# A change to a kernel

A Trainium2 kernel in raw Bass. Each change is traced through the code before it is run; then its result is given, and at the end why.

## The inputs

From the reference program:

~~~python
kernel_name = 'mk_hybrid_d1_jaxref_r8_f1d7cb'
~~~

The reference program's inputs, by name, type and shape:

~~~text
L0_attn_a_hidden_states: float32 [1, 2048, 256]
L0_attn_a_Wq: float32 [256, 384]
L0_attn_a_Wk: float32 [256, 384]
L0_attn_a_Wv: float32 [256, 384]
L0_attn_a_Wa: float32 [256, 6]
L0_attn_a_Wb: float32 [256, 6]
L0_attn_a_Wg: float32 [256, 384]
L0_attn_a_Wo: float32 [384, 256]
L0_attn_a_conv_q: float32 [384, 4]
L0_attn_a_conv_k: float32 [384, 4]
L0_attn_a_conv_v: float32 [384, 4]
L0_attn_a_rms_w: float32 [64]
L0_attn_b_Wq: float32 [256, 256]
L0_attn_b_Wkv: float32 [256, 64]
L0_attn_b_Wk: float32 [64, 256]
L0_attn_b_Wv: float32 [64, 256]
L0_attn_b_Wo: float32 [256, 256]
L0_ffn_gate_up_proj: float32 [8, 352, 256]
L0_ffn_down_proj: float32 [8, 256, 176]
L0_ffn_router_w: float32 [8, 256]
~~~

## The kernel

This version passes the check below. Parts that the changes do not touch are left out, as marked.

~~~python
from contextlib import ExitStack
import numpy as np
import concourse.bass as bass
from concourse import mybir
P = 128
F32 = mybir.dt.float32
F32R = mybir.dt.float32r
BF16 = mybir.dt.bfloat16
I32 = mybir.dt.int32
U32 = mybir.dt.uint32
ALU = mybir.AluOpType
ACT = mybir.ActivationFunctionType
AX = mybir.AxisListType
T, D = 2048, 256
KD = D // P
CH = 512
NCH = T // CH
TPC = CH // P
PAD = 4
EPS = 1e-5
HA, HV, TAPS = 6, 64, 4
UNITS = 2
VT, GT = 4, 3
# ... lines 24 to 34 left out
def now(it, k=1, n=1):
    return (it + 1) * n + k
def before(it, k=1, n=1):
    return it * n + k
def build(nc, t, out, stop=4):
    ctx = ExitStack()
    with ctx:
        def sb(name, shape, dt=F32):
            return ctx.enter_context(nc.sbuf_tensor(name, shape, dt))
        def sem(name):
            return ctx.enter_context(nc.semaphore(name))
# ... lines 46 to 50 left out
        xTh = sb("xTh", [P, KD, PAD + T], F32R)
        xTl = sb("xTl", [P, KD, PAD + T], F32R)
# ... lines 53 to 59 left out
        bank = [ctx.enter_context(nc.psum_tensor(f"bank{i}", [P, 2, CH], F32)) for i in range(4)]
        psY = bank[3]
        yT = psY[:].rearrange("p a b -> p (a b)")
        consts_in = early_sem("consts_in")
        x_chunk = [sem(f"x_chunk{c}") for c in range(NCH)]
        def xcols(it, t0=0, n=TPC):
            return x[:, bass.ds(it * (TPC * D) + t0 * D, n * D)]
# ... lines 67 to 73 left out
                self.mv_ready = early_sem(f"mv{ph}")
                self.vareps_ready = early_sem(f"vareps{ph}")
                self.rstd_ready = early_sem(f"rstd{ph}")
                self.xn_ready = early_sem(f"xn{ph}")
                self.xT_ready = early_sem(f"xT{ph}")
                self.xh_ready = early_sem(f"xh{ph}")
                self.xl_ready = early_sem(f"xl{ph}")
# ... lines 81 to 87 stand in the diff
                dve.wait_ge(tl.x_new, now(it + tl.turn0))
            for i in range(TPC):
                dve.bn_stats(stats[:, i, :], xcols(it, i, 1)).then_inc(tl.stat_ready, 1)
# ... lines 91 to 96 stand in the diff
            for i in range(TPC):
                dve.tensor_scalar(xn[:, it * TPC + i, :], xcols(it, i, 1), meanvar[:, i, 0:1], rstd[:, i:i + 1],
                                  ALU.subtract, ALU.mult).then_inc(tl.xn_ready, 1)
        def tail_split_dve(dve, tl, it):
            dve.wait_ge(tl.xh_ready, now(it + tl.turn0))
            dve.tensor_tensor(xTl[:, :, bass.ds(it * CH + tl.base, CH)], psY[:],
                              xTh[:, :, bass.ds(it * CH + tl.base, CH)].bitcast(F32),
                              ALU.subtract).then_inc(tl.xl_ready, 1)
        def tail_pool(pool, tl, it):
            pool.wait_ge(tl.mv_ready, now(it + tl.turn0, TPC, TPC))
            pool.wait_ge(tl.xn_ready, before(it + tl.turn0, TPC, TPC))
            pool.tensor_scalar(vareps[:], meanvar[:, :, 1], EPS, None, ALU.add).then_inc(tl.vareps_ready, 1)
            pool.wait_ge(tl.vareps_ready, now(it + tl.turn0))
            pool.tensor_tensor(rstd[:], vareps[:], minus_half[:, 0:TPC], ALU.pow).then_inc(tl.rstd_ready, 1)
        def tail_pe(pe, tl, it):
            pe.wait_ge(tl.xn_ready, now(it + tl.turn0, TPC, TPC))
            for k in range(KD):
                for i in range(TPC):
                    last = pe.transpose(psY[:, k, i * P:(i + 1) * P], xn[:, it * TPC + i, k * P:(k + 1) * P], ident[:])
            last.then_inc(tl.xT_ready, 1)
        def tail_act(act, tl, it):
            act.wait_ge(tl.xT_ready, now(it + tl.turn0))
            act.activation(xTh[:, :, bass.ds(it * CH + tl.base, CH)], psY[:], ACT.Copy).then_inc(tl.xh_ready, 1)
        t0 = Tail(0, base=PAD)
        zero_pad = early_sem("zero_pad")
        half_set = early_sem("half_set")
        padf = sb("padf", [P, KD * PAD])
        wts, wts_load, wts_clear, wts_prepare = expert_weights(nc, ctx, t, sem)
        rec_ctx, prep = ExitStack(), ExitStack()
        rec_wts, rec_load, rec_split_dve, rec_split_pool = recurrence_weights(nc, rec_ctx, prep, t, early_sem)
        with nc.Block() as block:
            @block.sync
            def _(sp):
                sp.dma_start(ident[:], t["ident"]).then_inc(consts_in, 16)
                for c in range(NCH):
# ... lines 132 to 137 left out
            def _(pool):
                credit(pool, (t0.rstd_ready, 1), (t0.vareps_ready, 1))
                pool.memset(minus_half[:], -0.5).then_inc(half_set, 1)
                pool.wait_ge(half_set, 1)
                for it in range(0, NCH):
                    tail_pool(pool, t0, it)
                rec_split_pool(pool)
            @block.vector
            def _(dve):
                credit(dve, (t0.stat_ready, TPC), (t0.mv_ready, TPC), (t0.xn_ready, TPC), (t0.xl_ready, 1))
                wts_clear(dve)
                dve.memset(padf[:], 0.0).then_inc(zero_pad, 1)
                dve.wait_ge(zero_pad, 1)
                for w in (xTh, xTl):
                    dve.tensor_copy(w[:, :, 0:PAD], padf[:].rearrange("p (k c) -> p k c", k=KD))\
                       .then_inc(zero_pad, 1)
# ... lines 154 to 160 stand in the diff
                wts_prepare(dve)
            @block.tensor
            def _(pe):
                credit(pe, (t0.xT_ready, 1))
                pe.wait_ge(consts_in, 16)
                for it in range(0, NCH):
                    pe.wait_ge(t0.xl_ready, before(it))
                    tail_pe(pe, t0, it)
            @block.scalar
            def _(act):
                credit(act, (t0.xh_ready, 1))
                for it in range(0, NCH):
                    tail_act(act, t0, it)
# ... lines 174 to 180 stand in the diff
        ffn_sems = {}
        stored = sem("stored")
        if stop > 1:
            experts(nc, wts, x, xn, xTh, xTl, stats, meanvar, vareps, rstd, minus_half, bank, sem, ffn_sems, ident, last=False)
        if stop > 2:
            attention(nc, t, x, xTh, xTl, xn, stats, meanvar, vareps, rstd, minus_half, bank, sem, ident)
        if stop > 3:
            experts(nc, wts, x, xn, xTh, xTl, stats, meanvar, vareps, rstd, minus_half, bank, sem, ffn_sems, ident, last=True,
# ... lines 189 to 191 left out
def recurrence_weights(nc, ctx, prep, t, sem):
    def sb(name, shape, dt=F32):
        return ctx.enter_context(nc.sbuf_tensor(name, shape, dt))
    wfh, wfl = sb("wfh", [P, KD, TAPS, 2 * P], F32R), sb("wfl", [P, KD, TAPS, 2 * P], F32R)
    wvh, wvl = sb("wvh", [P, KD, VT * P], F32R), sb("wvl", [P, KD, VT * P], F32R)
    wgh, wgl = sb("wgh", [P, KD, GT * P], F32R), sb("wgl", [P, KD, GT * P], F32R)
    woh, wol = sb("woh", [P, GT, D], F32R), sb("wol", [P, GT, D], F32R)
    wabh, wabl = sb("wabh", [P, KD, 2 * HA], F32R), sb("wabl", [P, KD, 2 * HA], F32R)
    sel = sb("sel", [2 * HA, 4, P], F32R)
    selr = sb("selr", [8, 2, P], F32R)
    headsum = sb("headsum", [P, 2, 8])
    convv = sb("convv", [P, VT, TAPS])
    rmsw = sb("rmsw", [P, GT])
    sscale = sb("sscale", [P, 2])
    def pb(name, shape, dt=F32):
        return prep.enter_context(nc.sbuf_tensor(name, shape, dt))
    wq_raw, wk_raw = pb("wq_raw", [P, KD, 2 * P]), pb("wk_raw", [P, KD, 2 * P])
    cq_raw, ck_raw = pb("cq_raw", [P, TAPS, 2 * P]), pb("ck_raw", [P, TAPS, 2 * P])
    freq = pb("freq", [P, 2 * P])
    wv_raw, wg_raw = pb("wv_raw", [P, KD, VT * P]), pb("wg_raw", [P, KD, GT * P])
    wo_raw, wab_raw = pb("wo_raw", [P, GT, D]), pb("wab_raw", [P, KD, 2 * HA])
    sel_raw, selr_raw = pb("sel_raw", [2 * HA, 4, P]), pb("selr_raw", [8, 2, P])
    kq, qq = pb("kq", [P, KD, TAPS, 2 * P]), pb("qq", [P, KD, TAPS, 2 * P])
# ... lines 215 to 217 left out
    loads = [(wk_raw[:], t["wk"].rearrange("(k p) m -> p k m", p=P)),
             (ck_raw[:], t["ck"].rearrange("(o j) m -> o j m", o=1).broadcast_to([P, TAPS, 2 * P])),
             (freq[:], t["freq"].broadcast_to([P, 2 * P])),
             (wq_raw[:], t["wq"].rearrange("(k p) m -> p k m", p=P)),
             (cq_raw[:], t["cq"].rearrange("(o j) m -> o j m", o=1).broadcast_to([P, TAPS, 2 * P])),
# ... lines 223 to 226 left out
             (sel_raw[:], t["sel"]), (selr_raw[:], t["selr"]),
             (headsum[:], t["headsum"]), (convv[:], t["convv"]), (rmsw[:], t["rmsw"]),
             (sscale[:], t["sscale"])]
    def load(sp):
        for dst, src in loads:
            sp.dma_start(dst, src).then_inc(a_in, 16)
    def split_dve(dve):
# ... lines 234 to 240 left out
        link(dve.tensor_tensor(ck_raw[:], ck_raw[:], freq[:].unsqueeze(1).broadcast_to([P, TAPS, 2 * P]), ALU.mult))
        for k in range(KD):
            link(dve.tensor_tensor(kq[:, k], ck_raw[:], wk_raw[:, k].unsqueeze(1).broadcast_to([P, TAPS, 2 * P]), ALU.mult))
        link(dve.tensor_copy(sel[:], sel_raw[:]))
        link(dve.tensor_copy(selr[:], selr_raw[:]))
        for h, l, raw in ((wvh, wvl, wv_raw), (wabh, wabl, wab_raw)):
# ... lines 247 to 249 left out
        link(dve.tensor_tensor(qq[:, KD - 1], cq_raw[:], wq_raw[:, KD - 1].unsqueeze(1).broadcast_to([P, TAPS, 2 * P]), ALU.mult))
        dve.wait_ge(prep_pool, KD)
        link(dve.tensor_tensor(kq[:], kq[:], qq[:], ALU.subtract))
        link(dve.tensor_copy(wfh[:], kq[:]))
        link(dve.tensor_tensor(wfl[:], kq[:], wfh[:].bitcast(F32), ALU.subtract))
    def split_pool(pool):
# ... lines 256 to 260 left out
            pool.wait_ge(prep_pool, n)
        pool.wait_ge(a_in, 16 * len(loads))
        link(pool.tensor_tensor(cq_raw[:], cq_raw[:], freq[:].unsqueeze(1).broadcast_to([P, TAPS, 2 * P]), ALU.mult))
        for k in range(KD - 1):
            link(pool.tensor_tensor(qq[:, k], cq_raw[:], wq_raw[:, k].unsqueeze(1).broadcast_to([P, TAPS, 2 * P]), ALU.mult))
        for h, l, raw in ((wgh, wgl, wg_raw), (woh, wol, wo_raw)):
            link(pool.tensor_copy(h[:], raw[:]))
# ... lines 268 to 274 stand in the diff
        def sb(name, shape, dt=F32):
            return ctx.enter_context(nc.sbuf_tensor(name, shape, dt))
        sem = osem
        whole = sb("whole", [P, 2, CH])
        angle = sb("angle", [P, 2, CH])
        vraw = sb("vraw", [P, VT, PAD + CH])
        vconv = sb("vconv", [P, VT, CH])
        w = sb("w", [P, GT, CH])
        o = sb("o", [P, GT, CH])
        gate = sb("gate", [P, GT, CH])
        sq = sb("sq", [P, GT, CH])
        oh, ol = sb("oh", [P, GT, CH], F32R), sb("ol", [P, GT, CH], F32R)
        carry = sb("carry", [P, GT])
        sg = sb("sg", [2 * HA, CH])
        sgh, sgl = sb("sgh", [2 * HA, CH], F32R), sb("sgl", [2 * HA, CH], F32R)
        ms = sb("ms", [P, TPC * HA])
        rms = sb("rms", [P, TPC * HA])
        rmsh, rmsl = sb("rmsh", [HA, CH], F32R), sb("rmsl", [HA, CH], F32R)
        psF, psV, psB = bank[0], bank[1], bank[2]
        f_ready = sem("f_ready")
        ab_ready = sem("ab_ready")
        vg_ready = sem("vg_ready")
        beta_ready = sem("beta_ready")
# ... lines 298 to 301 left out
        sg_ready = sem("sg_ready")
        vg_out = sem("vg_out")
# ... lines 304 to 309 left out
        sgl_ready = sem("sgl_ready")
        whole_ready = sem("whole_ready")
        angle_ready = sem("angle_ready")
        tap_done = sem("tap_done")
        halo_done = sem("halo_done")
        rot_done = sem("rot_done")
# ... lines 316 to 319 left out
        rms_ready = sem("rms_ready")
        rh_ready = sem("rh_ready")
        rl_ready = sem("rl_ready")
        o2_ready = sem("o2_ready")
        oh_ready = sem("oh_ready")
        ol_ready = sem("ol_ready")
        NVG = VT + GT
        NTAP = VT * TAPS
        NROT = 8
        with nc.Block() as block:
            @block.tensor
# ... lines 331 to 347 stand in the diff
                        cols = bass.ds(it * CH + PAD, CH)
                        for wt, xx in ((wh, xTh), (wl, xTh), (wh, xTl)):
                            last = pe.matmul(dst, wt[:, k, c0:c1], xx[:, k, cols],
                                             start=n == 0, stop=n == 3 * KD - 1)
                            n += 1
                    return last
                def value_or_gate(it, i):
                    pe.wait_ge(vg_out, now(it, i - 1, NVG))
                    if i == 0:
                        pe.wait_ge(angle_ready, now(it))
                    if i < VT:
                        mm = project(it, psV[:, i % 2], wvh, wvl, i * P, (i + 1) * P)
# ... lines 360 to 387 stand in the diff
                            last = pe.matmul(psB[:, 0, i * HA:(i + 1) * HA], sq[:, g, i * P:(i + 1) * P],
# ... lines 389 to 403 stand in the diff
                        n = 0
                        for g in range(GT):
                            for oo, ww in ((oh, woh), (ol, woh), (oh, wol)):
                                last = pe.matmul(yT[:, i * D:(i + 1) * D], oo[:, g, i * P:(i + 1) * P], ww[:, g],
# ... lines 408 to 437 stand in the diff
                    act.activation(whole[:], whole[:], ACT.Sin, bias=sscale[:, 1:2], scale=-TWO_PI)\
# ... lines 439 to 459 stand in the diff
                for it in range(0, NCH):
                    pool.wait_ge(ms_ready, now(it))
                    pool.wait_ge(rT_ready, before(it))
                    pool.tensor_tensor(rms[:], ms[:], minus_half[:, 0:TPC * HA], ALU.pow).then_inc(rms_ready, 1)
                    tail_pool(pool, tl, it)
            @block.vector
            def _(dve):
                credit(dve, (sgh_ready, 1), (sgl_ready, 1), (whole_ready, 1), (angle_ready, 1), (tap_done, NTAP),
                       (halo_done, 1), (rot_done, NROT), (scan_done, GT), (carry_done, 1), (gated, 1), (ms_ready, 1),
                       (rh_ready, 1), (rl_ready, 1), (o2_ready, GT), (oh_ready, 1), (ol_ready, 1), (tl.x_new, 1),
                       (tl.stat_ready, TPC), (tl.mv_ready, TPC), (tl.xn_ready, TPC), (tl.xl_ready, 1))
                dve.memset(vraw[:, :, 0:PAD], 0.0).then_inc(zeroed, 1)
                dve.memset(carry[:], 0.0).then_inc(zeroed, 1)
                dve.wait_ge(zeroed, 2)
                def start(it):
                    dve.wait_ge(f_ready, now(it))
# ... lines 476 to 499 stand in the diff
                    dve.tensor_tensor(o[:, 0:2], vconv[:, 0:2], cos01, ALU.mult).then_inc(rot_done, 1)
                    dve.tensor_tensor(o[:, 2], vconv[:, 2], whole[:, 1], ALU.mult).then_inc(rot_done, 1)
# ... lines 502 to 507 stand in the diff
                    dve.wait_ge(rot_done, now(it, 7, NROT))
                    dve.wait_ge(beta_ready, now(it))
# ... lines 510 to 515 stand in the diff
                    for g in range(GT):
                        dve.tensor_tensor_scan(o[:, g], psF[:, g // 2], w[:, g], carry[:, g:g + 1],
                                               ALU.mult, ALU.add).then_inc(scan_done, 1)
                    dve.wait_ge(scan_done, now(it, GT, GT))
# ... lines 520 to 534 stand in the diff
                        dve.scalar_tensor_tensor(sq[:, g], gate[:, g], rmsw[:, g:g + 1], psF[:, g // 2],
                                                 ALU.mult, ALU.mult).then_inc(o2_ready, 1)
                    dve.wait_ge(o2_ready, now(it, GT, GT))
                    dve.wait_ge(tl.y_ready, before(it + tl.turn0))
# ... lines 539 to 552 stand in the diff
    w = {"gu": sb("f_wgu", [P, KD, NE * 2 * FH]), "d": t["wd"],
         "rh": sb("f_wrh", [P, KD, NE], F32R), "rl": sb("f_wrl", [P, KD, NE], F32R),
         "lower": sb("f_lower", [P, NE * NE]), "tri": sb("f_tri", [P, P], BF16), "ones": sb("f_ones", [P, P], BF16),
         "tile": sb("f_tile", [1, SLOT_TILES])}
    small_in, w_in, prep, filled = sem("f_small_in"), sem("f_w_in"), sem("f_prep"), sem("f_filled")
    xs = [nc.dram_tensor(f"xs{h}", (SLOT_TILES * P, D), F32, kind="Internal").ap() for h in range(2)]
    ys = [nc.dram_tensor(f"ys{h}", (SLOT_TILES * P, D), F32, kind="Internal").ap() for h in range(2)]
# ... lines 560 to 582 left out
def experts(nc, wts, x, xn, xTh, xTl, stats, meanvar, vareps, rstd, minus_half, bank, osem, sems, ident, last, out=None, stored=None):
    w, w_in, filled, xs, ys = wts
    NT, TH = SLOT_TILES, T // P // 2
# ... lines 586 to 589 left out
    turn = int(last)
    ctx = ExitStack()
# ... lines 592 to 595 left out
    with ctx:
        def sb(name, shape, dt=F32):
            return ctx.enter_context(nc.sbuf_tensor(f"f{turn + 1}_{name}", shape, dt))
# ... lines 599 to 608 left out
        cnt, tiles_e, ends, adj, before_e = (sb(n, [P, NE]) for n in ("cnt", "tiles", "ends", "adj", "before"))
# ... lines 610 to 626 left out
        psG, psH, psY = bank[0], bank[1], bank[2]
        psX, psZ = bank[3][:, 0], bank[3][:, 1]
# ... lines 629 to 656 left out
        with nc.Block() as block:
            @block.sync
            def _(sp):
# ... lines 660 to 671 left out
                for s in range(-3, STEPS):
# ... lines 673 to 676 left out
                    if last and s - 1 in AT:
# ... lines 678 to 680 left out
                if last:
                    sp.wait_ge(stored, 16 * NU)
            @block.gpsimd
            def _(pool):
                def scatter(h):
                    pool.wait_ge(filled, 32)
                    pool.wait_ge(route, routed(h, SLOTS_KNOWN))
                    for i in range(TH):
                        for c in range(2):
                            pool.indirect_dma_start(xs[h], bass.IndirectOffsetOnAxis(slots[:, h, c, i:i + 1], 0),
                                                    xn[:, h * TH + i], None).then_inc(sent[h], 16)
                def gather(c):
# ... lines 693 to 698 left out
                    for e in range(2):
                        pool.indirect_dma_start(back[:, n % GB, e], None, ys[h],
                                                bass.IndirectOffsetOnAxis(slots[:, h, e, i:i + 1], 0)).then_inc(got[n % GB], 16)
                def deviation(c):
                    pool.wait_ge(mv_done, c + 1)
                    pool.tensor_scalar(vareps[:, 0:1], meanvar[:, 0, 1:2], EPS, None, ALU.add).then_inc(ve_done, 1)
# ... lines 705 to 709 left out
                for c in range(NU):
                    if c % TH == 0:
                        for ahead in range(GB - 1):
                            gather(c + ahead)
                    if c % TH + GB - 1 < TH:
                        gather(c + GB - 1)
                    if not last:
                        deviation(c)
            @block.tensor
            def _(pe):
                def logits(h):
                    if h == 0 and last:
                        pe.wait_ge(y_done, tiles(0))
                    for i in range(TH):
                        cols = slice((h * TH + i) * P, (h * TH + i + 1) * P)
                        n = 0
                        for k in range(KD):
                            for xx, ww in ((xTh, "rh"), (xTh, "rl"), (xTl, "rh")):
                                mm = pe.matmul(psY[:, h, i * NE:(i + 1) * NE], xx[:, k, cols], w[ww][:, k],
# ... lines 729 to 731 left out
                def ranks(h):
                    pe.wait_ge(route, routed(h, 9))
                    m = both[:].rearrange("p e i -> p (e i)")
                    for n, ww in enumerate(("tri", "ones")):
                        mm = pe.matmul(psY[:, h, (1 + n) * NE * TH:(2 + n) * NE * TH], w[ww][:], m, start=True, stop=True)
# ... lines 737 to 744 left out
                def gate_up(j):
# ... lines 746 to 753 left out
                    for k in range(KD):
                        mm = pe.matmul(psG[:, g % 2, 0:2 * FH], xt[:, g % 2, k * P:(k + 1) * P], w["gu"][:, k, bass.ds(e, 2 * FH)],
# ... lines 756 to 764 left out
                def down(j):
# ... lines 766 to 773 left out
                    pe.matmul(psY[:, g % 2, 0:D], hT0[:, g % 2], wd0[:, bass.ds(e, D)], start=True, stop=False)
                    pe.matmul(psY[:, g % 2, 0:D], hT1[:, g % 2], wd1[:, bass.ds(e, D)], start=False, stop=True)\
# ... lines 776 to 787 left out
                for s in range(STEPS):
# ... lines 789 to 796 left out
                    if not last and s - 1 in AT:
                        unit_transposed(AT[s - 1])
            @block.scalar
            def _(act):
                def x_out(j):
# ... lines 802 to 805 left out
                    act.activation(xt[:, g % 2], psX[:, 0:D], ACT.Copy).then_inc(xt_done, 1)
# ... lines 807 to 812 left out
                def y_copy(j):
# ... lines 814 to 817 left out
                    act.activation(yout[:, g % YB], psY[:, g % 2, 0:D], ACT.Copy).then_inc(y_done, 1)
                def unit_high(c):
                    act.wait_ge(xT_done, c + 1)
                    act.activation(xTh[:, :, c * P:(c + 1) * P], psZ[:, 0:D].rearrange("p (k c) -> p k c", k=KD), ACT.Copy)\
# ... lines 822 to 826 left out
                for s in range(STEPS):
# ... lines 828 to 833 left out
                    if not last and s - 1 in AT:
                        unit_high(AT[s - 1])
            @block.vector
            def _(dve):
                def routing(h):
# ... lines 839 to 851 left out
                    step(dve.tensor_copy(L[:], psY[:, h, 0:TH * NE].rearrange("p (t e) -> p t e", e=NE)))
                    step(dve.tensor_tensor(c1, by_j, by_e, ALU.is_ge))
                    step(dve.tensor_tensor(cmp1[:], cmp1[:], low, ALU.mult))
                    step(dve.tensor_tensor(c2, by_j, by_e, ALU.is_gt))
                    step(dve.tensor_tensor(cmp1[:], cmp1[:], cmp2[:], ALU.max))
                    step(dve.tensor_reduce(rank[:], c1, AX.X, ALU.add))
# ... lines 858 to 861 left out
                    pre, total = psY[:, h, NE * TH:2 * NE * TH], psY[:, h, 2 * NE * TH:3 * NE * TH]
                    step(dve.tensor_copy(tot[:], total))
                    step(dve.tensor_reduce(cnt[:], tot[:].rearrange("p (e i) -> p e i", e=NE), AX.X, ALU.add))
                    step(dve.tensor_scalar(tiles_e[:], cnt[:], P / 2 - 0.5, 1.0 / P, ALU.add, ALU.mult))
                    step(dve.tensor_scalar(tiles_e[:], tiles_e[:], MAGIC, -MAGIC, ALU.add, ALU.add))
                    step(dve.tensor_tensor_scan(ends[:], ones8[:, 0:NE], tiles_e[:], 0.0, ALU.mult, ALU.add))
                    step(dve.tensor_tensor(past[:], w["tile"][:].unsqueeze(2).broadcast_to([1, NT, NE]),
                                           ends[0:1].unsqueeze(1).broadcast_to([1, NT, NE]), ALU.is_ge))
                    step(dve.tensor_reduce(eidf[:], past[:], AX.X, ALU.add))
                    step(dve.tensor_scalar(eid_gu[:, h], eidf[:], NE - 1.0, 2.0 * FH, ALU.min, ALU.mult))
# ... lines 872 to 895 left out
                def hidden(j):
# ... lines 897 to 900 left out
                    dve.tensor_tensor(hid[:, g % 2], act_g[:, g % 2], psG[:, g % 2, FH:2 * FH], ALU.mult).then_inc(hid_done, 1)
# ... lines 902 to 928 left out
                def unit_low(c):
                    dve.wait_ge(xh_done, c + 1)
                    dve.tensor_tensor(xTl[:, :, c * P:(c + 1) * P], psZ[:, 0:D].rearrange("p (k c) -> p k c", k=KD),
                                      xTh[:, :, c * P:(c + 1) * P].bitcast(F32), ALU.subtract).then_inc(xl_done, 1)
# ... lines 933 to 946 left out
def host_inputs(a):
# ... lines 948 to 956 left out
    sel = np.zeros((2 * HA, 4, P), np.float32)
# ... lines 958 to 992 left out
def attention(nc, t, x, xTh, xTl, xn, stats, meanvar, vareps, rstd, minus_half, bank, sem, ident):
# ... lines 994 to 1002 left out
    ctx = ExitStack()
    with ctx:
        def sb(name, shape, dt=F32):
            return ctx.enter_context(nc.sbuf_tensor("b_" + name, shape, dt))
# ... lines 1007 to 1040 left out
        psY, psX = bank[3][:, 0], bank[3][:, 1]
# ... lines 1042 to 1086 left out
        with nc.Block() as block:
            @block.sync
            def _(sp):
# ... lines 1090 to 1094 left out
                def stack_q(hc):
# ... lines 1096 to 1100 left out
                    for half in range(2):
                        for blk, src in enumerate((qh, ql, qh)):
                            rows = slice(64 * half + HD * blk, 64 * half + HD * blk + HD)
                            sp.dma_start(QS[rows, :, ring2(hc)].bitcast(F32),
                                         src[64 * half:64 * half + 64].bitcast(F32)).then_inc(q_in[hc % 2], 16)
                def stack_k(hc):
# ... lines 1107 to 1111 left out
                    for half in range(2):
                        for blk, src in enumerate((kh, kh, kl)):
                            rows = slice(64 * half + HD * blk, 64 * half + HD * blk + HD)
                            sp.dma_start(KS[rows, :, ring2(hc)].bitcast(F32),
                                         src[64 * half:64 * half + 64].bitcast(F32)).then_inc(k_in[hc % 2], 16)
# ... lines 1117 to 1140 left out
            def _(pool):
# ... lines 1142 to 1155 left out
                def rstd_of(b):
                    pool.wait_ge(mv_done, b + 1)
                    pool.tensor_scalar(vareps[:, 0:1], meanvar[:, 0, 1:2], EPS, None, ALU.add).then_inc(ve_done, 1)
# ... lines 1159 to 1177 left out
            def _(pe):
                def project(dst, name, c0, c1, hc):
                    n = 0
                    for k in range(KD):
                        for w, xx in ((wh, xTh), (wl, xTh), (wh, xTl)):
                            mm = pe.matmul(dst, w[name][:, k, c0:c1], xx[:, k, hc * 2 * P:(hc + 1) * 2 * P],
                                           start=n == 0, stop=n == 3 * KD - 1)
                            n += 1
                    return mm
                def task(what, hc):
                    if what == "lat":
# ... lines 1189 to 1194 left out
                        project(psJ[0:LAT, 0:2 * P], "bkv", 0, LAT, hc).then_inc(lat_ready, 1)
# ... lines 1196 to 1346 left out
                def project_out(b):
                    pe.wait_ge(ol_done, b + 1)
                    if b == 0:
                        pe.wait_ge(wl_done, 5)
                    n = 0
                    for k in range(KD):
                        for oo, w in ((oTh, wh), (oTl, wh), (oTh, wl)):
                            mm = pe.matmul(psY[:, D:2 * D], oo[:, k], w["bo"][:, k], start=n == 0, stop=n == 3 * KD - 1)
                            n += 1
                    mm.then_inc(y_ready, 1)
# ... lines 1357 to 1403 left out
            def _(act):
                def task(what, hc):
                    if what == "lat":
# ... lines 1407 to 1409 left out
                        act.activation(lath[:], psJ[0:LAT, 0:2 * P], ACT.Copy).then_inc(lath_done, 1)
                    elif what == "q":
# ... lines 1412 to 1414 left out
                        act.activation(qh[:].rearrange("p k c -> p (k c)"), psJ, ACT.Copy).then_inc(qh_done, 1)
                    elif what == "k":
# ... lines 1417 to 1419 left out
                        act.activation(kh[:].rearrange("p k c -> p (k c)"), psJ, ACT.Copy).then_inc(kh_done, 1)
                    else:
# ... lines 1422 to 1427 left out
                        act.activation(V[:, r:r + 2, :, 0:HD],
                                       psJ.rearrange("p (j h d) -> p j h d", j=2, d=HD), ACT.Copy).then_inc(v_done, 1)
# ... lines 1430 to 1444 left out
                def values_out(b):
                    act.wait_ge(pv_done, quad(b, NQUAD))
                    if b > 0:
                        act.wait_ge(o_ready, b)
                    act.activation(OT[:], psO, ACT.Copy).then_inc(ot_done, 1)
                def max_out(n):
# ... lines 1451 to 1453 left out
                    act.activation(nmT[:, n % 2], psJ[0:HB, 0:P], ACT.Copy).then_inc(nmt_done, 1)
                def out_high(b):
# ... lines 1456 to 1458 left out
                    act.activation(oTh[:].rearrange("p k c -> p (k c)"), psY[:, 0:D], ACT.Copy).then_inc(oh_done, 1)
# ... lines 1460 to 1463 left out
                for i, n in enumerate(shapes):
                    act.wait_ge(w_in[n], 16)
                    act.activation(wh[n][:], raw[n], ACT.Copy).then_inc(wh_done, 1)
# ... lines 1467 to 1488 left out
            def _(dve):
# ... lines 1490 to 1509 left out
                def maxima_persist(n):
                    if n >= 2:
                        dve.wait_ge(mt_ready, n - 1)
                    if n == 0:
                        dve.wait_ge(m_done, quad(0, NQUAD))
                        dve.tensor_scalar(nm[:, 0], m[:].rearrange("p h s -> p (h s)"), -1.0, None, ALU.mult).then_inc(nm_done, 1)
# ... lines 1516 to 1521 left out
                    dve.scalar_tensor_tensor(nm[:, n % 2], m[:].rearrange("p h s -> p (h s)"), -1.0,
                                             mp[:].rearrange("p h s -> p (h s)"), ALU.mult, ALU.min).then_inc(nm_done, 1)
                def normalize(b):
# ... lines 1525 to 1529 left out
                    dve.tensor_tensor(on[:].rearrange("p (h d) -> p h d", d=HD), o_heads[:, :, 0:HD],
                                      rinv[:].unsqueeze(2).broadcast_to([P, HB, HD]), ALU.mult).then_inc(on_done, 1)
# ... lines 1532 to 1535 left out
                def add_and_stats(b):
                    dve.wait_ge(y_ready, b + 1)
                    dve.tensor_tensor(xblk(b), psY[:, D:2 * D], xblk(b), ALU.add).then_inc(x_new, 1)
# ... lines 1539 to 1550 left out
                def tail_low(b):
                    dve.wait_ge(xh_done, b + 1)
                    dve.tensor_tensor(xTl[:, :, b * P:(b + 1) * P], psJ[:, 0:D].rearrange("p (k c) -> p k c", k=KD),
                                      xTh[:, :, b * P:(b + 1) * P].bitcast(F32), ALU.subtract).then_inc(xl_done, 1)
# ... lines 1555 to 1613 left out
~~~

## The check

Each version is built for the chip and then run in the instruction-level simulator with its race detector on. The run must end, and the outputs must be finite and agree with the reference within bounds. A version can fail by a data race, a semaphore race, a deadlock, NaN or inf, wrong values, a read of memory that it has not written, or a refusal by the build. The simulator fills memory that was never written with NaN and refuses most reads of bytes that still belong to an earlier tile.

## Change 1, to the kernel above

~~~diff
--- before.py
+++ after.py
@@ -81,7 +81,7 @@
         def credit(eng, *sems):
             for s, n in sems:
                 eng.sem_inc(s, n)
-        def tail_norm_dve(dve, tl, it, add):
+        def tail_stats_dve(dve, tl, it, add):
             if add:
                 dve.wait_ge(tl.y_ready, now(it + tl.turn0))
                 dve.tensor_tensor(xcols(it), yT, xcols(it), ALU.add).then_inc(tl.x_new, 1)
@@ -91,6 +91,7 @@
             dve.wait_ge(tl.stat_ready, now(it + tl.turn0, TPC, TPC))
             for i in range(TPC):
                 dve.bn_aggr(meanvar[:, i, :], stats[:, i, :]).then_inc(tl.mv_ready, 1)
+        def tail_xn_dve(dve, tl, it):
             dve.wait_ge(tl.mv_ready, now(it + tl.turn0, TPC, TPC))
             dve.wait_ge(tl.rstd_ready, now(it + tl.turn0))
             dve.wait_ge(tl.xT_ready, before(it + tl.turn0))
@@ -154,7 +155,8 @@
                 for c in range(NCH + 1):
                     if c < NCH:
                         dve.wait_ge(x_chunk[c], 16)
-                        tail_norm_dve(dve, t0, c, add=False)
+                        tail_stats_dve(dve, t0, c, add=False)
+                        tail_xn_dve(dve, t0, c)
                     if c > 0:
                         tail_split_dve(dve, t0, c - 1)
                 rec_split_dve(dve)
@@ -174,7 +176,7 @@
         prep.close()
         tl = Tail("N")
         if stop > 0:
-            recurrence(nc, ctx, rec_ctx, rec_wts, x, xTh, xTl, yT, psY, bank, tl, credit, tail_norm_dve, tail_split_dve,
+            recurrence(nc, ctx, rec_ctx, rec_wts, x, xTh, xTl, yT, psY, bank, tl, credit, tail_stats_dve, tail_xn_dve, tail_split_dve,
                        tail_pool, tail_pe, tail_act, early_sem, ident, minus_half)
         nc.clear_and_free_semaphores(early_sems)
         nc.all_engine_barrier()
@@ -268,7 +270,7 @@
             link(pool.tensor_tensor(l[:], raw[:], h[:].bitcast(F32), ALU.subtract))
     wts = (wfh, wfl, wvh, wvl, wgh, wgl, woh, wol, wabh, wabl, sel, selr, headsum, convv, rmsw, sscale)
     return wts, load, split_dve, split_pool
-def recurrence(nc, octx, ctx, wts, x, xTh, xTl, yT, psY, bank, tl, credit, tail_norm_dve, tail_split_dve,
+def recurrence(nc, octx, ctx, wts, x, xTh, xTl, yT, psY, bank, tl, credit, tail_stats_dve, tail_xn_dve, tail_split_dve,
                tail_pool, tail_pe, tail_act, osem, ident, minus_half):
     wfh, wfl, wvh, wvl, wgh, wgl, woh, wol, wabh, wabl, sel, selr, headsum, convv, rmsw, sscale = wts
     with ctx:
@@ -331,17 +333,19 @@
             def _(pe):
                 credit(pe, (vg_ready, NVG), (f_ready, 1), (ab_ready, 1), (beta_ready, 1), (alpha_ready, 1),
                        (ss_ready, 1), (rT_ready, 1), (rb_ready, 1), (tl.y_ready, 1), (tl.xT_ready, 1))
-                def angles(it):
-                    for u in range(UNITS):
-                        n = 0
-                        for j in range(TAPS):
-                            for k in range(KD):
-                                cols = bass.ds(it * CH + PAD - TAPS + 1 + j, CH)
-                                for wt, xx in ((wfh, xTh), (wfl, xTh), (wfh, xTl)):
-                                    last = pe.matmul(psV[:, u], wt[:, k, j, u * P:(u + 1) * P], xx[:, k, cols],
-                                                     start=n == 0, stop=n == 3 * KD * TAPS - 1)
-                                    n += 1
-                    last.then_inc(f_ready, 1)
+                def angles(it, u):
+                    if u == 0 and it > 0:
+                        pe.wait_ge(vg_out, now(it - 1, NVG, NVG))
+                    n = 0
+                    for j in range(TAPS):
+                        for k in range(KD):
+                            cols = bass.ds(it * CH + PAD - TAPS + 1 + j, CH)
+                            for wt, xx in ((wfh, xTh), (wfl, xTh), (wfh, xTl)):
+                                last = pe.matmul(psV[:, u], wt[:, k, j, u * P:(u + 1) * P], xx[:, k, cols],
+                                                 start=n == 0, stop=n == 3 * KD * TAPS - 1)
+                                n += 1
+                    if u == UNITS - 1:
+                        last.then_inc(f_ready, 1)
                 def project(it, dst, wh, wl, c0, c1):
                     n = 0
                     for k in range(KD):
@@ -360,28 +364,27 @@
                     else:
                         mm = project(it, psV[:, i % 2], wgh, wgl, (i - VT) * P, (i - VT + 1) * P)
                     mm.then_inc(vg_ready, 1)
-                def start(it):
-                    pe.wait_ge(rl_ready, before(it))
-                    project(it, psB[0:2 * HA, 0], wabh, wabl, 0, 2 * HA).then_inc(ab_ready, 1)
-                    for i in range(2):
-                        value_or_gate(it, i)
-                def chunk(it, ahead):
-                    for i in range(2, NVG):
-                        value_or_gate(it, i)
-                        if i == VT - 1:
-                            pe.wait_ge(sgl_ready, now(it))
-                            for u in range(UNITS):
-                                pe.matmul(psB[:, u], sel[:, 2 + u], sgh[:], start=True, stop=False)
-                                last = pe.matmul(psB[:, u], sel[:, 2 + u], sgl[:], start=False, stop=True)
-                            last.then_inc(beta_ready, 1)
+                def decays(it):
+                    if it > 0:
+                        pe.wait_ge(rot_done, now(it - 1, NROT, NROT))
+                        pe.wait_ge(rl_ready, before(it))
+                    project(it, psB[0:2 * HA, 1], wabh, wabl, 0, 2 * HA).then_inc(ab_ready, 1)
+                def betas(it):
+                    pe.wait_ge(sgl_ready, now(it))
+                    if it > 0:
+                        pe.wait_ge(rms_ready, before(it))
+                        pe.wait_ge(rl_ready, before(it))
+                    for u in range(UNITS):
+                        pe.matmul(psB[:, u], sel[:, 2 + u], sgh[:], start=True, stop=False)
+                        last = pe.matmul(psB[:, u], sel[:, 2 + u], sgl[:], start=False, stop=True)
+                    last.then_inc(beta_ready, 1)
+                def alphas(it):
                     pe.wait_ge(o2_ready, before(it, GT, GT))
                     for u in range(UNITS):
                         pe.matmul(psF[:, u], sel[:, u], sgh[:], start=True, stop=False)
                         last = pe.matmul(psF[:, u], sel[:, u], sgl[:], start=False, stop=True)
                     last.then_inc(alpha_ready, 1)
-                    if ahead:
-                        pe.wait_ge(vg_out, now(it, NVG, NVG))
-                        angles(it + 1)
+                def squares(it):
                     for g in range(GT):
                         pe.wait_ge(sq_ready, now(it, g + 1, GT))
                         for i in range(TPC):
@@ -389,15 +392,20 @@
                                              headsum[:, g // 2, 0:HA], start=g == 0 and i == 0, stop=g == GT - 1,
                                              skip_group_check=True)
                     last.then_inc(ss_ready, 1)
+                def rms_transposed(it, ahead):
                     pe.wait_ge(rms_ready, now(it))
+                    if ahead:
+                        pe.wait_ge(sg_ready, now(it + 1))
                     for i in range(TPC):
                         last = pe.transpose(psB[0:HA, 1, i * P:(i + 1) * P], rms[:, i * HA:(i + 1) * HA], ident[:])
                     last.then_inc(rT_ready, 1)
+                def rms_spread(it):
                     pe.wait_ge(rl_ready, now(it))
                     for u in range(UNITS):
                         pe.matmul(psF[:, u], selr[0:HA, u], rmsh[:], start=True, stop=False)
                         last = pe.matmul(psF[:, u], selr[0:HA, u], rmsl[:], start=False, stop=True)
                     last.then_inc(rb_ready, 1)
+                def project_out(it):
                     pe.wait_ge(ol_ready, now(it))
                     pe.wait_ge(tl.xl_ready, before(it + tl.turn0))
                     for i in range(TPC):
@@ -408,30 +416,56 @@
                                                  start=n == 0, stop=n == 3 * GT - 1)
                                 n += 1
                     last.then_inc(tl.y_ready, 1)
+                for u in range(UNITS):
+                    angles(0, u)
+                decays(0)
+                for i in range(VT):
+                    value_or_gate(0, i)
+                betas(0)
+                for i in range(VT, NVG):
+                    value_or_gate(0, i)
+                alphas(0)
+                for it in range(NCH):
+                    ahead = it + 1 < NCH
                     if ahead:
-                        start(it + 1)
-                    tail_pe(pe, tl, it)
-                angles(0)
-                start(0)
-                for it in range(0, NCH - 1):
-                    chunk(it, ahead=True)
-                chunk(NCH - 1, ahead=False)
+                        angles(it + 1, 0)
+                    if it > 0:
+                        tail_pe(pe, tl, it - 1)
+                    if ahead:
+                        angles(it + 1, 1)
+                        decays(it + 1)
+                    squares(it)
+                    if ahead:
+                        value_or_gate(it + 1, 0)
+                        value_or_gate(it + 1, 1)
+                    rms_transposed(it, ahead)
+                    if ahead:
+                        value_or_gate(it + 1, 2)
+                        value_or_gate(it + 1, 3)
+                    rms_spread(it)
+                    if ahead:
+                        value_or_gate(it + 1, VT)
+                        value_or_gate(it + 1, VT + 1)
+                    project_out(it)
+                    if ahead:
+                        betas(it + 1)
+                        value_or_gate(it + 1, VT + 2)
+                        alphas(it + 1)
+                tail_pe(pe, tl, NCH - 1)
             @block.scalar
             def _(act):
                 credit(act, (sg_ready, 1), (vg_out, NVG), (abs_ready, 1), (cos_ready, 1), (sin_ready, 1),
                        (sq_ready, GT), (tl.xh_ready, 1))
-                def start(it):
+                def sigmoids(it):
                     act.wait_ge(ab_ready, now(it))
                     act.wait_ge(sgl_ready, before(it))
-                    act.activation(sg[:], psB[0:2 * HA, 0], ACT.Sigmoid).then_inc(sg_ready, 1)
+                    act.activation(sg[:], psB[0:2 * HA, 1], ACT.Sigmoid).then_inc(sg_ready, 1)
+                def values_out(it):
                     act.wait_ge(halo_done, before(it))
-                    for i in range(2):
+                    for i in range(VT):
                         act.wait_ge(vg_ready, now(it, i + 1, NVG))
                         act.activation(vraw[:, i, PAD:PAD + CH], psV[:, i % 2], ACT.Copy).then_inc(vg_out, 1)
-                def chunk(it, ahead):
-                    for i in range(2, VT):
-                        act.wait_ge(vg_ready, now(it, i + 1, NVG))
-                        act.activation(vraw[:, i, PAD:PAD + CH], psV[:, i % 2], ACT.Copy).then_inc(vg_out, 1)
+                def turns(it):
                     act.wait_ge(angle_ready, now(it))
                     act.activation(whole[:], angle[:], ACT.Abs).then_inc(abs_ready, 1)
                     act.wait_ge(abs_ready, now(it))
@@ -439,21 +473,30 @@
                        .then_inc(cos_ready, 1)
                     act.activation(angle[:, 0], angle[:, 0], ACT.Sin, scale=TWO_PI)
                     act.activation(angle[:, 1], angle[:, 1], ACT.Sin, scale=sscale[:, 0:1]).then_inc(sin_ready, 1)
+                def gates(it):
                     act.wait_ge(o2_ready, before(it, GT, GT))
                     for i in range(VT, NVG):
                         act.wait_ge(vg_ready, now(it, i + 1, NVG))
                         act.activation(gate[:, i - VT], psV[:, i % 2], ACT.Silu).then_inc(vg_out, 1)
+                def squares(it):
                     act.wait_ge(ol_ready, before(it))
                     for g in range(GT):
                         act.wait_ge(scan_done, now(it, g + 1, GT))
                         act.activation(sq[:, g], o[:, g], ACT.Square).then_inc(sq_ready, 1)
-                    if ahead:
-                        start(it + 1)
-                    tail_act(act, tl, it)
-                start(0)
-                for it in range(0, NCH - 1):
-                    chunk(it, ahead=True)
-                chunk(NCH - 1, ahead=False)
+                sigmoids(0)
+                values_out(0)
+                turns(0)
+                gates(0)
+                for it in range(NCH):
+                    if it > 0:
+                        tail_act(act, tl, it - 1)
+                    squares(it)
+                    if it + 1 < NCH:
+                        sigmoids(it + 1)
+                        values_out(it + 1)
+                        turns(it + 1)
+                        gates(it + 1)
+                tail_act(act, tl, NCH - 1)
             @block.gpsimd
             def _(pool):
                 credit(pool, (tl.rstd_ready, 1), (tl.vareps_ready, 1), (rms_ready, 1))
@@ -476,24 +519,26 @@
                     dve.tensor_scalar(whole[:], psV[:], MAGIC, -MAGIC, ALU.add, ALU.add).then_inc(whole_ready, 1)
                     dve.wait_ge(whole_ready, now(it))
                     dve.tensor_tensor(angle[:], psV[:], whole[:], ALU.subtract).then_inc(angle_ready, 1)
-                def chunk(it, ahead):
+                def decays(it):
                     dve.wait_ge(sg_ready, now(it))
                     dve.wait_ge(alpha_ready, before(it))
                     dve.tensor_copy(sgh[:], sg[:]).then_inc(sgh_ready, 1)
                     dve.wait_ge(sgh_ready, now(it))
                     dve.tensor_tensor(sgl[:], sg[:], sgh[:].bitcast(F32), ALU.subtract).then_inc(sgl_ready, 1)
-                    for j in range(TAPS):
-                        for i in range(VT):
-                            src = vraw[:, i, PAD - TAPS + 1 + j:PAD - TAPS + 1 + j + CH]
-                            if j == 0:
-                                dve.wait_ge(vg_out, now(it, i + 1, NVG))
-                                dve.tensor_scalar(vconv[:, i], src, convv[:, i, 0:1], None, ALU.mult)\
-                                   .then_inc(tap_done, 1)
-                            else:
-                                dve.wait_ge(tap_done, now(it, (j - 1) * VT + i + 1, NTAP))
-                                dve.scalar_tensor_tensor(vconv[:, i], src, convv[:, i, j:j + 1], vconv[:, i],
-                                                         ALU.mult, ALU.add).then_inc(tap_done, 1)
-                    dve.tensor_copy(vraw[:, :, 1:PAD], vraw[:, :, CH + 1:CH + PAD]).then_inc(halo_done, 1)
+                def taps(it, j):
+                    for i in range(VT):
+                        src = vraw[:, i, PAD - TAPS + 1 + j:PAD - TAPS + 1 + j + CH]
+                        if j == 0:
+                            dve.wait_ge(vg_out, now(it, i + 1, NVG))
+                            dve.tensor_scalar(vconv[:, i], src, convv[:, i, 0:1], None, ALU.mult)\
+                               .then_inc(tap_done, 1)
+                        else:
+                            dve.wait_ge(tap_done, now(it, (j - 1) * VT + i + 1, NTAP))
+                            dve.scalar_tensor_tensor(vconv[:, i], src, convv[:, i, j:j + 1], vconv[:, i],
+                                                     ALU.mult, ALU.add).then_inc(tap_done, 1)
+                    if j == TAPS - 1:
+                        dve.tensor_copy(vraw[:, :, 1:PAD], vraw[:, :, CH + 1:CH + PAD]).then_inc(halo_done, 1)
+                def rotate(it):
                     dve.wait_ge(tap_done, now(it, NTAP, NTAP))
                     dve.wait_ge(sin_ready, now(it))
                     cos01 = whole[:, 0].unsqueeze(1).broadcast_to([P, 2, CH])
@@ -502,6 +547,7 @@
                     dve.tensor_tensor(w[:, 0], vconv[:, 1], angle[:, 0], ALU.mult).then_inc(rot_done, 1)
                     dve.tensor_tensor(w[:, 1], vconv[:, 0], angle[:, 0], ALU.mult).then_inc(rot_done, 1)
                     dve.tensor_tensor(w[:, 2], vconv[:, 3], angle[:, 1], ALU.mult).then_inc(rot_done, 1)
+                def write(it):
                     dve.wait_ge(rot_done, now(it, 5, NROT))
                     dve.tensor_tensor(w[:, 0], o[:, 0], w[:, 0], ALU.subtract).then_inc(rot_done, 1)
                     dve.tensor_tensor(w[:, 1:3], o[:, 1:3], w[:, 1:3], ALU.add).then_inc(rot_done, 1)
@@ -510,6 +556,7 @@
                     beta01 = psB[:, 0].unsqueeze(1).broadcast_to([P, 2, CH])
                     dve.tensor_tensor(w[:, 0:2], w[:, 0:2], beta01, ALU.mult)
                     dve.tensor_tensor(w[:, 2], w[:, 2], psB[:, 1], ALU.mult).then_inc(rot_done, 1)
+                def scans(it):
                     dve.wait_ge(rot_done, now(it, 8, NROT))
                     dve.wait_ge(alpha_ready, now(it))
                     dve.wait_ge(carry_done, before(it))
@@ -520,15 +567,18 @@
                     dve.tensor_copy(carry[:], o[:, :, CH - 1]).then_inc(carry_done, 1)
                     dve.wait_ge(vg_out, now(it, NVG, NVG))
                     dve.tensor_tensor(gate[:], gate[:], o[:], ALU.mult).then_inc(gated, 1)
+                def mean_squares(it):
                     dve.wait_ge(ss_ready, now(it))
                     dve.wait_ge(rms_ready, before(it))
                     dve.tensor_scalar(ms[:], psB[:, 0, 0:TPC * HA], EPS, None, ALU.add).then_inc(ms_ready, 1)
+                def rms_split(it):
                     dve.wait_ge(rT_ready, now(it))
                     dve.wait_ge(rb_ready, before(it))
                     dve.tensor_copy(rmsh[:], psB[0:HA, 1]).then_inc(rh_ready, 1)
                     dve.wait_ge(rh_ready, now(it))
                     dve.tensor_tensor(rmsl[:], psB[0:HA, 1], rmsh[:].bitcast(F32), ALU.subtract)\
                        .then_inc(rl_ready, 1)
+                def outputs(it):
                     dve.wait_ge(rb_ready, now(it))
                     dve.wait_ge(gated, now(it))
                     for g in range(GT):
@@ -539,14 +589,36 @@
                     dve.tensor_copy(oh[:], sq[:]).then_inc(oh_ready, 1)
                     dve.wait_ge(oh_ready, now(it))
                     dve.tensor_tensor(ol[:], sq[:], oh[:].bitcast(F32), ALU.subtract).then_inc(ol_ready, 1)
+                start(0)
+                decays(0)
+                for j in range(TAPS):
+                    taps(0, j)
+                rotate(0)
+                write(0)
+                scans(0)
+                for it in range(NCH):
+                    ahead = it + 1 < NCH
                     if ahead:
                         start(it + 1)
-                    tail_norm_dve(dve, tl, it, add=True)
+                    mean_squares(it)
+                    if ahead:
+                        decays(it + 1)
+                        taps(it + 1, 0)
+                    rms_split(it)
+                    if ahead:
+                        taps(it + 1, 1)
+                    outputs(it)
+                    if ahead:
+                        taps(it + 1, 2)
+                        taps(it + 1, 3)
+                    tail_stats_dve(dve, tl, it, add=True)
+                    if ahead:
+                        rotate(it + 1)
+                    tail_xn_dve(dve, tl, it)
+                    if ahead:
+                        write(it + 1)
+                        scans(it + 1)
                     tail_split_dve(dve, tl, it)
-                start(0)
-                for it in range(0, NCH - 1):
-                    chunk(it, ahead=True)
-                chunk(NCH - 1, ahead=False)
 def expert_weights(nc, octx, t, sem):
     def sb(name, shape, dt=F32):
         return octx.enter_context(nc.sbuf_tensor(name, shape, dt))
~~~

### Trace

1. Hunks in order.
- `tail_norm_dve` splits into `tail_stats_dve` and `tail_xn_dve`; the first-phase caller runs both back to back; both names are passed to `recurrence`.
- PE `angles(it,u)`: one unit per call into `psV[:,u]`, with a `vg_out` wait at u=0.
- PE `decays`: the ab projection moves from `psB[0:12,0]` to `psB[0:12,1]`. `betas`, `alphas`, `squares`, `rms_transposed`, `rms_spread` and `project_out` become functions.
- New PE order: work for chunk it+1 is interleaved with chunk it, and `tail_pe` is deferred one trip.
- ACT: `sigmoids` reads `psB[..,1]`; new order with `values_out`, `turns`, `gates`; `tail_act` is deferred one trip.
- DVE: split into `decays`, `taps`, `rotate`, `write`, `scans`, `mean_squares`, `rms_split`, `outputs`, with a new order.

2. Counting. Credits preload each semaphore with n, so `now(it,k,n)` means the k-th increment of chunk it, and `before(it,k,n)` means the k-th increment of chunk it-1. The first phase keeps its instruction order unchanged.

3. Prologue, chunk 0.
- PE `angles(0)` raises `f_ready`; DVE `start(0)` raises `angle_ready`.
- PE `decays(0)` feeds ACT `sigmoids(0)`, then DVE `decays(0)` raises `sgl_ready`.
- `value_or_gate(0,i)` waits `vg_out >= now(0,i-1,7)` = 6+i: 6, 7, 8, 9 for i=0..3. The credit gives 7 and the ACT copies supply the rest.
- `betas(0)` passes on `sgl_ready` = 2.
- Gates i=4..6 need `vg_out` 10, 11, 12. ACT `turns(0)` needs only `angle_ready`, and `gates(0)` waits `o2_ready >= before(0,3,3)` = 3, which is credited.
- `alphas(0)` passes; DVE `taps`, `rotate`, `write` and `scans(0)` finish, the last needing `vg_out` = 14.
The prologue completes.

4. Queues for trip it=0.
- PE: angles(1,0), angles(1,1), decays(1), squares(0), vg(1,0), vg(1,1), rms_transposed(0), vg(1,2), vg(1,3), rms_spread(0), vg(1,4), vg(1,5), project_out(0), betas(1), vg(1,6), alphas(1).
- ACT: squares(0), sigmoids(1), values_out(1), turns(1), gates(1).
- DVE: start(1), mean_squares(0), decays(1), taps(1,0), rms_split(0), taps(1,1), outputs(0), and onward.

5. Start of the trip. `angles(1,0)` waits `vg_out >= now(0,7,7)` = 14, met. `decays(1)` waits `rot_done >= now(0,8,8)` = 16, met by `write(0)`, and `rl_ready >= before(1)` = 2. `rl_ready` holds the credit 1, and its next increment comes from DVE `rms_split(0)`. Does `rms_split(0)` depend on anything behind `decays(1)` in PE's program?

6. Following that wait. `rms_split(0)` opens with `dve.wait_ge(rT_ready, now(it))` = 2. `rT_ready` holds the credit 1, and it is raised only by `last.then_inc(rT_ready, 1)` in PE `rms_transposed(0, ahead)`. In the loop body `decays(it + 1)` stands before `squares(it)` and `rms_transposed(it, ahead)`. The `pe.wait_ge(rl_ready, before(it))` inside `decays(1)` blocks PE before those transposes are issued.

7. Checking the index against the passing code. There, `start(it+1)` carried the same `before(it)` wait with it+1 as argument, also 2 for `start(1)`. It was called after `pe.wait_ge(rl_ready, now(it))` of chunk 0, also 2, so it was already satisfied. `before(1)` = 1·1+1 = 2 and `now(0)` = 1·1+1 = 2 are the same count: the rms split of chunk 0. The credit list on DVE shows `(rl_ready, 1)`, and the only increment shown is the `rmsl` subtract. The move of the call ahead of `rms_transposed(0)` turns the wait into a cycle: PE `decays(1)` waits `rl_ready` 2, which needs DVE `rms_split(0)`, which needs `rT_ready` 2, which needs PE `rms_transposed(0)`, later in the same program.

8. State at the stall.
- PE sits in `decays(1)` with `rl_ready` = 1, needing 2.
- DVE finishes `start(1)` on `f_ready` = 3 and stops in `mean_squares(0)` on `ss_ready >= 2`, since PE `squares(0)` is also behind the blocked wait.
- ACT finishes `squares(0)` and stops in `sigmoids(1)` on `ab_ready >= 3`.
- Pool stops on `ms_ready >= 2`.
No engine can advance, whatever the timing.

9. A second cycle further on. DVE `taps(1,0)` waits `vg_out >= now(1,i+1,7)` up to 18, which needs PE `vg(1,2)` and `vg(1,3)`; these follow `rms_transposed(0)`, whose needs (`rms_ready` from Pool after `mean_squares(0)`, `sg_ready` 3) are available, so that part resolves. PE `vg(1,4)`, `vg(1,5)` precede `project_out(0)`: vg(1,5) needs `vg_out` = 18, met by `values_out(1)`. Later, DVE `tail_split_dve(0)` follows `scans(1)` and needs `tail_act(0)` after `tail_pe(0)` in trip 1, after `angles(2,0)` with `vg_out` = 21 from `gates(1)`, which needs `o2_ready` of chunk 0, available. These orders close; the step heading's suspicion of another cycle does not hold, and the only cycle found is step 7.

10. Are any races reached before the stall?
- `psB[0:12,1]` in the prologue: `betas(0)` overwrites it after `sgl_ready` 2, which follows `sg_ready` 2 through DVE `decays(0)`, so the ACT read is finished.
- `psV` in the prologue: vg(0,0) waits `angle_ready`, after both DVE reads. vg(0,1) follows in PE order behind that wait. Each later slot reuse waits the `vg_out` of the copy two back.
- `angles(1,u)` overwrites `psV` after `vg_out` 14, which covers all ACT reads of chunk 0.
- ACT `turns(0)` follows four copies, as before, and still waits `angle_ready`.
- DVE `start(1)` writes `whole` and `angle`, last read by `rotate(0)` on DVE. `write(0)` waited `rot_done` 13, covering all five rotate reads, and `rotate(0)` waited `sin_ready`, after ACT's accesses. The lines left out near the cos activation are unchanged.
- ACT `squares(0)` writes `sq` after `ol_ready` (credit) and reads `o` after `scan_done`.
- `sel`, `wabh` and the other weights come from the earlier block, read as in the prologue of the passing order.
Each of these is ordered by a printed wait.

11. Build legality. No new tiles, shapes or dtypes. `psB[0:2*HA, 1]` is one 512-column fp32 bank starting at partition 0, within the one-bank limit of a matmul output. The new names `tail_stats_dve` and `tail_xn_dve` are passed in matching positions at the call and the definition.

12. Weighing. The cycle of step 7 arises in trip 0 on every schedule, and step 10 found no unordered access ahead of it. Later hazards, such as the ACT read of `psB[..,1]` beside other `psB` traffic, lie beyond the stall and are never reached. The forecast is a deadlock, with PE held at `pe.wait_ge(rl_ready, before(it))` in `decays(1)`.

Verdict before the run: it deadlocks (chance of passing: 2 in 100).

### Result

The version deadlocked.

~~~text
DeadlockException: Deadlock detected!
simulate(): machine quiescent with 40 timeline(s) still parked — deadlock:
  core 0 I-1130: parked on SemWait { wait: SyncWait { sync_type: semaphore, id: 135, ant_name: Some("ab_ready"), wait_mode: sem_ge_imm, wait_value: Some(3), wait_reg: None }, receive_overhead_ns: 4 }
  core 0 I-1239: parked on SemWait { wait: SyncWait { sync_type: semaphore, id: 159, ant_name: Some("ms_ready"), wait_mode: sem_ge_imm, wait_value: Some(2), wait_reg: None }, receive_overhead_ns: 8 }
  core 0 I-1367: parked on SemWait { wait: SyncWait { sync_type: semaphore, id: 139, ant_name: Some("ss_ready"), wait_mode: sem_ge_imm, wait_value: Some(2), wait_reg: None }, receive_overhead_ns: 11 }
  core 0 I-1727: parked on SemWait { wait: SyncWait { sync_type: semaphore, id: 97, ant_name: Some("barrier_Pool_Activation_PE_DVE_SP_release"), wait_mode: sem_ge_imm, wait_value: Some(1), wait_reg: None }, receive_overhead_ns: 0 }
  core 0 I-491: parked on SemWait { wait: SyncWait { sync_type: semaphore, id: 162, ant_name: Some("rl_ready"), wait_mode: sem_ge_imm, wait_value: Some(2), wait_reg: None }, receive_overhead_ns: 29 }
[cut]
~~~

## Trying a fix

Step 7 found this cycle: `rl_ready` parked at 2 is PE's wait in `decays(1)`; `ss_ready` 2, `ms_ready` 2 and `ab_ready` 3 starve behind it. The needed older read of `psB[.., 1]` is already covered by the `rl_ready` wait in `betas(0)`, so this wait can go.

~~~diff
--- before.py
+++ after.py
@@ -368,5 +368,4 @@
                     if it > 0:
                         pe.wait_ge(rot_done, now(it - 1, NROT, NROT))
-                        pe.wait_ge(rl_ready, before(it))
                     project(it, psB[0:2 * HA, 1], wabh, wabl, 0, 2 * HA).then_inc(ab_ready, 1)
                 def betas(it):
~~~

`decays(it)` now waits only for `write(it - 1)` through `rot_done`. The older rms split was awaited by `betas(it - 1)`, and `rms_transposed(it - 1, ahead)` waits `sg_ready` before reusing the bank. `betas(it)` keeps its `rl_ready` wait. Following the queues through trips 0 and 1 shows no second cycle. The new risk is a race that the stall hid in the reordered tails or in left-out lines; the printed waits cover those buffers, so a pass is likely. Chance of passing: 88 in 100.

The patched version passed the check.

The run confirms that the cycle is gone and that this order of calls passes without the wait; the patched version was not run on a chip. It cures the fault, adds no order and gives up none of the interleaving. The cause's "already covered by the `rl_ready` wait in `betas(0)`" is false: that wait stands under `if it > 0`. `decays(1)` has no older rms split to wait for; `betas(1)` and `betas(2)` cover `decays(2)` and `decays(3)`.

## Why change 1 failed

The rule comes from the code: each engine runs its program in order, so a `wait_ge` can never be met by an increment that depends on a later instruction of the same engine.

In the passing kernel, `start(it + 1)` carried this wait, but was called after `pe.wait_ge(rl_ready, now(it))` had already seen the same count.

A chip would hang too (not run); the Trainium skill's Debugging Trainium Hangs names unsatisfiable semaphore waits as a cause.

The trace in hindsight. Steps 5 to 7 decided it, and the run bears them out.

Two sentences of step 10 go too far, and neither touches the verdict. No lines are left out near the cos activation. Not every bullet is ordered by a printed wait: the weights come from the earlier block, and no wait on them is printed in this one.

Step 9 raised and withdrew a second cycle; the patched version keeps those orders and ran to the end, so no second deadlock stands. The later `psB` traffic left open in step 12 also stands in the patched version, where the simulator reported no race. In step 10's bullet on `whole`, the cos activation's `.then_inc(cos_ready, 1)` is printed and no printed DVE line waits on `cos_ready`; the order rests on `sin_ready`, raised by a later ACT instruction.

To carry over. When calls change their order in an engine's program, turn each wait that now stands earlier relative to other work into a number, find the increment that reaches it, and check that nothing this increment depends on now stands later in the waiting engine's program.
